# A change to a kernel

A Trainium2 kernel in raw Bass. Each change is traced through the code before it is run; then its result is given, and at the end why.

## The inputs

From the reference program:

~~~python
kernel_name = 'mk_xattn_seq_d2_seqx_r2_97a2a7'
~~~

The reference program's inputs, by name, type and shape:

~~~text
x: float32 [8, 512, 640]
ctx_2048: float32 [8, 77, 1024]
fside_S_0: float32 [512]
L0_xattn_Wq: float32 [640, 640]
L0_xattn_Wk: float32 [640, 1024]
L0_xattn_Wv: float32 [640, 1024]
L0_xattn_Wk_ip: float32 [640, 1024]
L0_xattn_Wv_ip: float32 [640, 1024]
L0_xattn_Wo: float32 [640, 640]
L0_xattn_bo: float32 [640]
L1_xattn_W_q: float32 [640, 640]
L1_xattn_W_k: float32 [1024, 640]
L1_xattn_W_v: float32 [1024, 640]
L1_xattn_W_k_ip: float32 [1024, 640]
L1_xattn_W_v_ip: float32 [1024, 640]
L1_xattn_W_out: float32 [640, 640]
L1_xattn_b_out: float32 [640]
~~~

## The kernel

This version passes the check below. Parts that the changes do not touch are left out, as marked.

~~~python
from contextlib import ExitStack
import concourse.bass as bass
from concourse import mybir
F32 = mybir.dt.float32
F32R = mybir.dt.float32r
I32 = mybir.dt.int32
ALU = mybir.AluOpType
ACT = mybir.ActivationFunctionType
AX = mybir.AxisListType
B, S, C, E_CTX, L = 8, 512, 640, 1024, 77
H = 20
D = C // H
P = 128
N_IP = 4
L_TEXT = L - N_IP
KC = C // P
KE = E_CTX // P
NT = S // P
HG = P // D
G = H // HG
GL = HG * L
SCALE = float(D) ** -0.5
SEM_SCALE = 0.5
EPS = 1e-12
WIN = 96
WIN_IP = WIN + HG * N_IP
E_PAD = WIN - L + 1
E_ROW = NT * GL + E_PAD
TOK = B * L
SLOTS = 10
RSQRT_MAGIC = 0x5F3759DF - (1 << 22)
NEWTON_STEPS = 3
PASSES = ((0, 0), (0, 1), (1, 0))
def program(nc, xT, ctxT, mask, L0_WqT, L0_WkT, L0_WvT, L0_WoT, L0_bo, L1_Wq, L1_Wk, L1_Wv, L1_Wkip, L1_Wvip,
            L1_Wo, L1_bo, outT):
    x1T = nc.dram_tensor("x1T", (B, C, S), F32, kind="Internal").ap()
    keys = [nc.dram_tensor(f"keys{i}", (B, P, 2, G, L), F32, kind="Internal").ap() for i in range(2)]
    values = [nc.dram_tensor(f"values{i}", (TOK, C), F32, kind="Internal").ap() for i in range(2)]
    values_ip = nc.dram_tensor("values_ip", (B * N_IP, C), F32, kind="Internal").ap()
    gram = nc.dram_tensor("gram", (B, L, L), F32, kind="Internal").ap()
    split_weights = [nc.dram_tensor(f"split_weights{i}", (P, 2, KC, C), F32, kind="Internal").ap() for i in range(2)]
    with ExitStack() as ctx:
        sb = lambda name, shape, dt: ctx.enter_context(nc.sbuf_tensor(name, shape, dt))
        wq_hl = sb("wq_hl", [P, 2, KC, C], F32R)
        wo_hl = sb("wo_hl", [P, 2, KC, C], F32R)
        with ExitStack() as early:
            craw = early.enter_context(nc.sbuf_tensor("craw", [P, KE, TOK], F32))
        x_hl = sb("x_hl", [P, 2, KC, S], F32R)
        context_block(nc, ctxT, [L0_WkT, L0_WvT, L1_Wkip, L1_Wvip, L1_Wk, L1_Wv],
                      {"wq0": L0_WqT, "wo0": L0_WoT, "wq1": L1_Wq, "wo1": L1_Wo}, xT[0], keys, values, values_ip, gram,
# ... lines 51 to 53 left out
def context_block(nc, ctxT, weights, later_weights, x0, keys, values, values_ip, gram, split_weights, wq_hl, wo_hl, x_hl, craw):
    K0, V0, KIP, VIP, K1, V1 = range(6)
    TB = -(-TOK // P)
    NB_H = B // 2
    HALF = NB_H * L
    NIP = B * N_IP
    KM = (G + 1) // 2
    VC = C // 2
    BANKS = 6
    K_RING = 3
# ... lines 64 to 71 left out
    for i, chunk in enumerate(chunks):
        loads += chunks[i + 1:i + 2] + beside.get(chunk, [])
    k_parts = lambda load: ((0, KE // 2), (KE // 2, KE)) if load in chunks else ((0, KC // 2 + 1), (KC // 2 + 1, KC))
    ctx_parts = [(0, 0, KE // 2), (0, KE // 2, KE), (1, 0, KE)]
    with ExitStack() as ctx:
        sb = lambda name, shape, dt=F32: ctx.enter_context(nc.sbuf_tensor(name, shape, dt))
        ps = lambda name, shape: ctx.enter_context(nc.psum_tensor(name, shape, F32))
        sem = lambda name: ctx.enter_context(nc.semaphore(name))
        chl = sb("chl", [P, 2, KE, TOK], F32R)
        cip = sb("cip", [P, 2, KE, NIP], F32R)
        cipsq = sb("cipsq", [P, KE, NIP])
        raw = [sb(f"raw{i}", [P, KC * C]) for i in range(2)]
        whl = [sb(f"whl{i}", [P, 2, KE, KM * P], F32R) for i in range(2)]
        kst = [sb(f"kst{i}", [P, 2, HALF], F32R) for i in range(K_RING)]
# ... lines 86 to 112 left out
        def units_of(chunk):
            j, c0, n = chunk
            if j in (K0, K1):
                return [(j, m, h) for h in range(2) for m in range(c0 // P, (c0 + n) // P)]
            return [(j, t, c0) for t in range(1 if j in (KIP, VIP) else TB)]
# ... lines 118 to 126 left out
        def read_out(u):
            if u in kindex:
                return k_lo, kindex[u] + 1
            if u[0] == KIP:
                return kip_cp[kip_engine(u)], 1
            return v_cp[vindex[u] % 2], vindex[u] // 2 + 1
        def raw_view(load, q):
            if load in chunks:
                return raw[q % 2][:, 0:KE * load[2]].rearrange("p (k c) -> p k c", k=KE)
            n = S if load == X0 else C
            return raw[q % 2][:, 0:KC * n].rearrange("p (k c) -> p k c", k=KC)
        def split_target(load):
            if load in chunks:
                return whl[chunks.index(load) % 2][:, :, :, 0:load[2]]
            return {WQ1: wq_hl, WO1: wo_hl, X0: x_hl, WQ0: wq_hl, WO0: wo_hl}[load][:]
# ... lines 142 to 144 left out
            def load(q, what, ks=None):
                if what in chunks:
                    j, c0, n = what
                    src = weights[j][:, c0:c0 + n]
                else:
                    src = x0 if what == X0 else later_weights[what]
                dst, src = raw_view(what, q), src.rearrange("(k p) c -> p k c", p=P)
                return pool.dma_start(dst, src) if ks is None else pool.dma_start(dst[:, ks[0]:ks[1]], src[:, ks[0]:ks[1]])
            def load_ctx(i):
                h, k0, k1 = ctx_parts[i]
                pool.dma_start(craw[:, k0:k1, h * HALF:(h + 1) * HALF],
                               ctxT.rearrange("(k p) t -> p k t", p=P)[:, k0:k1, h * HALF:(h + 1) * HALF]).then_inc(ctx_in[i], 16)
# ... lines 157 to 176 left out
            def store_k(u):
                i = kindex[u]
                j, m, h = u
                sp.wait_ge(k_lo, i + 1)
                sp.wait_ge(k_hi, i + 1)
                for hl in range(2):
                    sp.dma_start(keys[0 if j == K0 else 1][h * NB_H:(h + 1) * NB_H, :, hl, m, :].rearrange("b p l -> p b l"),
                                 kst[i % K_RING][:, hl, :].bitcast(F32).rearrange("p (b l) -> p b l", l=L)).then_inc(k_out[i % K_RING], 16)
            def store_v(u):
                e, i = vindex[u] % 2, vindex[u] // 2
                j, t, c0 = u
                n = rows_of(j, t)
                sp.wait_ge(v_cp[e], i + 1)
                dst = values_ip if j == VIP else values[0 if j == V0 else 1][t * P:t * P + n, :]
                sp.dma_start(dst[:, c0:c0 + VC], vst[e][i % 2][0:n, :]).then_inc(v_out[e][i % 2], 16)
# ... lines 192 to 215 left out
        def _(act):
            def split_ctx(i):
                h, k0, k1 = ctx_parts[i]
                at = slice(h * HALF, (h + 1) * HALF)
                act.wait_ge(ctx_in[i], 16)
                nc.scalar.activation(chl[:, 0, k0:k1, at], craw[:, k0:k1, at], ACT.Copy).then_inc(c_hi, 1)
            def split(q, part):
                what = loads[q]
# ... lines 224 to 260 left out
            def split_both(what):
                for part in range(2):
                    split(loads.index(what), part)
            for i, chunk in enumerate(chunks):
                for what in chunks[i + 1:i + 2]:
                    split_both(what)
                for n, u in enumerate(units_of(chunk)):
                    if n == 3:
                        for what in beside.get(chunk, []):
                            split_both(what)
                    if u in kindex or u[0] == KIP and kip_engine(u) == 0 or u in vindex and vindex[u] % 2 == 0:
                        evac(u)
                if chunk == v0b:
# ... lines 274 to 281 left out
        def _(dve):
            def split_ctx(i):
                h, k0, k1 = ctx_parts[i]
                at = slice(h * HALF, (h + 1) * HALF)
                dve.wait_ge(c_hi, i + 1)
                nc.vector.tensor_tensor(chl[:, 1, k0:k1, at], craw[:, k0:k1, at], chl[:, 0, k0:k1, at].bitcast(F32),
                                        ALU.subtract).then_inc(c_lo, 1)
            def split(q, part):
                what = loads[q]
                dve.wait_ge(w_hi, 2 * q + part + 1)
                k0, k1 = k_parts(what)[part]
                w = split_target(what)
                nc.vector.tensor_tensor(w[:, 1, k0:k1], raw_view(what, q)[:, k0:k1], w[:, 0, k0:k1].bitcast(F32),
                                        ALU.subtract).then_inc(w_lo, 1)
# ... lines 296 to 326 left out
            def split_both(what):
                for part in range(2):
                    split(loads.index(what), part)
            for i, chunk in enumerate(chunks):
# ... lines 331 to 340 left out
                for n, u in enumerate(units_of(chunk)):
                    if n == 3:
                        for what in beside.get(chunk, []):
                            split_both(what)
                    if u in kindex or u[0] == KIP and kip_engine(u) == 1 or u in vindex and vindex[u] % 2 == 1:
                        evac(u)
                if chunk == k0b:
# ... lines 348 to 361 left out
        def _(pe):
            for chunk in chunks:
                j, c0, n_cols = chunk
                q, w = loads.index(chunk), whl[chunks.index(chunk) % 2]
                for u in units_of(chunk):
# ... lines 367 to 369 left out
                    if i >= BANKS:
                        pe.wait_ge(*read_out(units[i - BANKS]))
                    if chunk == chunks[0] and u[2] == 1 or j == KIP:
                        pe.wait_ge(c_lo, len(ctx_parts))
                    if j == KIP:
# ... lines 375 to 414 left out
def attention_block(nc, xs, split_weights, bias, keys, values, mask, values_ip, gram, wq_hl, wo_hl, x_hl):
    PV_LAG = (6, 7)
    NEWTON = 4 * NEWTON_STEPS
    keys_of = lambda layer: (L, L_TEXT)[layer]
    row_parts = lambda n: [slice(0, n)] if n == L else [slice(0, n - 1), slice(n - 1, n)]
    PARTS = len(row_parts(L_TEXT))
    with ExitStack() as ctx:
        sb = lambda name, shape, dt=F32: ctx.enter_context(nc.sbuf_tensor(f"a_{name}", shape, dt))
        ps = lambda name, shape: ctx.enter_context(nc.psum_tensor(f"a_{name}", shape, F32))
        sem = lambda name: ctx.enter_context(nc.semaphore(f"a_{name}"))
# ... lines 425 to 431 left out
        ident = sb("ident", [P, P])
        bias_c = sb("bias_c", [P, 2, KC])
        mask_c = sb("mask_c", [P, NT])
        row_max = sb("row_max", [P, 2 * HG])
# ... lines 436 to 454 left out
        g_ps = ps("g_ps", [P, NT, WIN])
        w1_in = [sem(f"w1_in{c}") for c in range(KC)]
        small_in = sem("small_in")
        zeroed, keys_zeroed, ident_0, consts, ones_set = sem("zeroed"), sem("keys_zeroed"), sem("ident_0"), sem("consts"), sem("ones_set")
# ... lines 459 to 462 left out
        val_in = sem("val_in")
        x_hi, x_lo = sem("x_hi"), sem("x_lo")
        qp_ready, op_ready = sem("qp_ready"), sem("op_ready")
        q_hi, q_lo = sem("q_hi"), sem("q_lo")
        s_ready, max_done, sub_done, exp_done = sem("s_ready"), sem("max_done"), sem("sub_done"), sem("exp_done")
        den_done, rden_done, prob_done = sem("den_done"), sem("rden_done"), sem("prob_done")
        t_ready, t_copied = sem("t_ready"), sem("t_copied")
        pv_ready, o_hi, o_lo = sem("pv_ready"), sem("o_hi"), sem("o_lo")
        y_out = sem("y_out")
        att_done = sem("att_done")
# ... lines 473 to 480 left out
        def schedule(engine, half):
            half(0, 0, 0, None, 0)
            with engine.Fori(0, (B - 2) // 2) as pair:
                half(2 * pair + 1, 1, 0, 0, 0)
                half(2 * pair + 2, 0, 0, 0, 0)
            half(B - 1, 1, 0, 0, 1)
            half(B, 0, 1, 0, 1)
            with engine.Fori(0, (B - 2) // 2) as pair:
                half(2 * pair + B + 1, 1, 1, 1, 1)
                half(2 * pair + B + 2, 0, 1, 1, 1)
            half(2 * B - 1, 1, 1, 1, None)
            half(2 * B, 0, None, 1, None)
        def of(n, parity, cur, prev, slot, lag, count, stride=1, layers=(0, 1)):
            for back in range(2):
                i, rest = divmod(slot + SLOTS * back - lag, stride)
                layer = prev if back else cur
                if rest == 0 and 0 <= i < count and layer in layers:
                    return n - back, parity ^ back, i, layer
            return None
        def s_unit(*a):
            return of(*a, lag=1, count=2 * G)
        def t_unit(*a):
            return of(*a, lag=4, count=2 * G)
        def pv_unit(*a):
            return of(*a, lag=PV_LAG[0], count=G, stride=2, layers=(0,)) or ip_pv_unit(*a)
        def ip_pv_unit(*a):
            return of(*a, lag=PV_LAG[1], count=G, stride=2, layers=(1,))
        def norm_unit(*a):
            return of(*a, lag=6, count=G, stride=2, layers=(1,))
        def first(m, i=0):
            return isinstance(m, int) and m == 0 and i == 0
        def ring_count(m, par, k):
            return 8 * KC * (m - par) + 16 * ((par * KC + k) // 2 + 1)
        def x_count(m, par, k):
            return ring_count(m, par, k) - 16 * ((KC + 1 - (par * KC + k) % 2) // 2)
        def load_x(sp, m, k, layer, par):
            i = (m - 1) * KC + k
            ring = (par * KC + k) % 2
            if layer == 1:
                sp.wait_ge(out_done[ring], ring_count(m - B, par, k) if isinstance(m, int) else 8 * B * G)
            if not (isinstance(m, int) and i < 2):
                sp.wait_ge(x_hi, i - 1)
                sp.wait_ge(x_lo, i - 1)
            sp.dma_start(xraw[ring][:], xs[layer][m - B * layer, k]).then_inc(x_in[ring], 16)
        def load_res(sp, m, par, c, layer):
            ring = (par * G + c) % 2
            if c >= 2:
                sp.wait_ge(y_out, m * G + c - 1)
            sp.dma_start(res[ring][:], xs[layer][m - B * layer, c]).then_inc(res_in[ring], 16)
        def store_out(sp, m, par, c, layer):
            sp.wait_ge(y_out, m * G + c + 1)
            ring = (par * G + c) % 2
            sp.dma_start(xs[layer + 1][m - B * layer, c], outs[ring][:]).then_inc(out_done[ring], 16)
        def load_w1(sp, i, c):
            sp.wait_ge((qp_ready, op_ready)[i], G * (B - 1) + c + 1)
            cols = slice(c * P, (c + 1) * P)
            sp.dma_start((wq_hl, wo_hl)[i][:, :, :, cols].bitcast(F32), split_weights[i][:, :, :, cols]).then_inc(w1_in[c], 16)
        def load_keys(sp, m, g, layer):
            for j in range(HG):
                rows = slice(j * D, (j + 1) * D)
                sp.dma_start(key_bd[rows, :, g, j * L:(j + 1) * L].bitcast(F32),
                             keys[layer][m - B * layer, rows, :, g, :]).then_inc(key_in[g], 16)
        def load_gram(sp, r):
            for rows in row_parts(L_TEXT):
                sp.dma_start(gm[rows, 0:L], gram[r, rows]).then_inc(gm_in, 16)
        def load_values(sp, m, layer):
            b = m - B * layer
            if isinstance(m, int) and m == B:
                sp.dma_start(val[L_TEXT:L, :], val[WIN - N_IP:WIN, :]).then_inc(val_in, 16)
            for rows in row_parts(keys_of(layer)):
                sp.dma_start(val[rows, :], values[layer].rearrange("(b l) c -> b l c", l=L)[b, rows]).then_inc(val_in, 16)
            if layer == 1:
                vip = values_ip.rearrange("(b n) (g j d) -> b n g j d", n=N_IP, j=HG, d=D)
                for j in range(HG):
                    rows = slice(WIN + j * N_IP, WIN + (j + 1) * N_IP)
                    sp.dma_start(val[rows, :].rearrange("p (g j d) -> p g j d", j=HG, d=D)[:, :, j, :],
                                 vip[b, :, :, j, :]).then_inc(valip_in, 16)
        def values_count(m, layer):
            return 16 * (m + 1) if layer == 0 else 16 * (B + 1) + 16 * PARTS * (m - B + 1)
        def pair_view(u):
            m, par, i, layer = u
            g, tp = divmod(i, 2)
            return e_v[g][:, 2 * tp:2 * tp + 2, :, 0:keys_of(layer)]
        def split_x_lo(pool, n, k, par):
            i = (n - 1) * KC + k
            pool.wait_ge(x_hi, i + 1)
            nc.gpsimd.tensor_tensor(x_hl[:, 1, k, :], xraw[(par * KC + k) % 2][:], x_hl[:, 0, k, :].bitcast(F32),
                                    ALU.subtract).then_inc(x_lo, 1)
        def normalise(pool, m, par, i, layer):
            pool.wait_ge(rden_done, 10 * m + i + 1)
            r = den[:, 1, :].rearrange("p (t h) -> p t h", h=HG)
            v = pair_view((m, par, i, layer))
            nc.gpsimd.tensor_tensor(v, v, r.unsqueeze(3).to_broadcast([P, 2, HG, keys_of(layer)]), ALU.mult).then_inc(prob_done, 1)
        def pip_rows(m, mp, g, layer, two):
            return (pT[(mp * G + g) % 2][WIN:WIN_IP, 2 * two:2 * two + 2, :],
                    o_ps[WIN:WIN_IP, :].unsqueeze(1).to_broadcast([HG * N_IP, 2, S]))
# ... lines 577 to 600 left out
        def _(sp):
# ... lines 602 to 609 left out
            sp.dma_start(mask_c[:], mask).then_inc(small_in, 16)
            def half(n, par, cur, prev, nxt):
                has_cur, has_prev, more = cur is not None, prev is not None, nxt is not None
                for slot in range(SLOTS):
                    if slot == 4 and prev == 1 and cur == 1:
                        sp.wait_ge(g_ready, 20 * (n - B))
                        load_gram(sp, n - B)
                    if slot in (3, 4) and has_prev:
                        load_res(sp, n - 1, 1 - par, slot - 3, prev)
                    if slot in (3, 4) and more:
                        load_x(sp, n + 1, slot - 3, nxt, 1 - par)
                    if slot == 1 and has_prev and has_cur:
                        sp.wait_ge(s_ready, 10 * n)
                        load_keys(sp, n, G - 1, cur)
                    if has_cur and more and slot in (3, 5, 7, 9):
                        g = (slot - 3) // 2
                        sp.wait_ge(s_ready, 10 * n + 2 * g + 2)
                        load_keys(sp, n + 1, g, nxt)
                    if slot == 5 and has_prev and has_cur:
                        sp.wait_ge(pv_ready, G * n)
                        load_values(sp, n, cur)
                    if slot >= 5 and more and slot < 8:
                        load_x(sp, n + 1, slot - 3, nxt, 1 - par)
                    if isinstance(n, int) and n == B - 1 and 3 <= slot < 3 + KC:
                        load_w1(sp, 0, slot - 3)
                    if isinstance(n, int) and n == B and slot > G:
                        load_w1(sp, 1, slot - G - 1)
                    if slot >= 6 and has_prev:
                        store_out(sp, n - 1, 1 - par, slot - 6, prev)
                    if slot >= 5 and slot < 8 and has_prev:
                        load_res(sp, n - 1, 1 - par, slot - 3, prev)
                if isinstance(n, int) and n == B:
                    load_w1(sp, 1, KC - 1)
                if has_prev:
                    store_out(sp, n - 1, 1 - par, G - 1, prev)
            schedule(sp, half)
            for r in range(2):
                sp.wait_ge(out_done[r], 16 * (2 * B * G // 2))
        @block.gpsimd
        def _(pool):
# ... lines 650 to 657 left out
            nc.gpsimd.memset(e[:, :, NT * GL:E_ROW], 0.0).then_inc(consts, 1)
            def half(n, par, cur, prev, nxt):
                for slot in range(SLOTS):
                    a = (n, par, cur, prev, slot)
                    if u := norm_unit(*a):
                        refine_norm(pool, *u)
                    if u := s_unit(*a):
                        normalise(pool, *u)
                    if (u := of(*a, lag=6, count=G, stride=2, layers=(0,))) and isinstance(u[0], int) and u[0] == B - 1:
                        pool.wait_ge(t_ready, 10 * u[0] + 2 * u[2] + 2)
                        nc.gpsimd.memset(e_v[u[2]][:, :, :, L_TEXT:L], 1.0).then_inc(ones_set, 1)
                    if slot >= 5 and nxt is not None:
                        split_x_lo(pool, n + 1, slot - 5, 1 - par)
            schedule(pool, half)
        @block.scalar
        def _(act):
            def split_x_hi(n, k, par):
                ring = (par * KC + k) % 2
                act.wait_ge(x_in[ring], x_count(n, par, k))
                if k == 0:
                    act.wait_ge(qp_ready, G * n)
                nc.scalar.activation(x_hl[:, 0, k, :], xraw[ring][:], ACT.Copy).then_inc(x_hi, 1)
            def half(n, par, cur, prev, nxt):
                has_cur, has_prev, more = cur is not None, prev is not None, nxt is not None
                for slot in range(SLOTS):
                    a = (n, par, cur, prev, slot)
                    ipu = ip_pv_unit(*a)
                    if not ipu and (u := pv_unit(*a)):
                        evac_o(*u)
                    u = t_unit(*a)
# ... lines 688 to 695 left out
                    if ipu:
                        act.wait_ge(it_ready, G * (ipu[0] - B) + ipu[2] + 1)
                        nc.scalar.activation(*pip_rows(*ipu, 0), ACT.Copy).then_inc(it_copied[0], 1)
                    if v := s_unit(*a):
                        m, mp, i, layer = v
                        act.wait_ge(sub_done, 10 * m + i + 1)
                        if layer == 1:
                            g, tp = divmod(i, 2)
# ... lines 704 to 720 left out
            def copy_dot(m, mp, i, layer, hh):
                g, hp = divmod(i, 2)
                r = m - B
                act.wait_ge(prod_done, 20 * r + 2 * i + hh + 1)
                if hp == 0 and hh == 0 and not (isinstance(r, int) and G * r + g < 2):
                    act.wait_ge(ip_step, 5 * (G * r + g - 2) + 1)
                nc.scalar.activation(dot[(mp * G + g) % 2][:, 2 * hp + hh], prod[hh][:, :, L_TEXT:L], ACT.Copy).then_inc(dot_done, 1)
            def evac_o(m, mp, g, layer):
                act.wait_ge(pv_ready, G * m + g + 1)
                nc.scalar.activation(o_hl[mp][:, 0, g, :], o_ps[:], ACT.Copy).then_inc(o_hi, 1)
            schedule(act, half)
        @block.vector
        def _(dve):
            for g in range(G):
                nc.vector.memset(key_bd[:, :, g].bitcast(F32), 0.0).then_inc(keys_zeroed, 1)
            def split_o_lo(m, mp, g, layer):
                dve.wait_ge(o_hi, G * m + g + 1)
                nc.vector.tensor_tensor(o_hl[mp][:, 1, g, :], o_ps[:], o_hl[mp][:, 0, g, :].bitcast(F32),
                                        ALU.subtract).then_inc(o_lo, 1)
            def softmax_front(m, mp, i, layer):
                g, tp = divmod(i, 2)
                LT = keys_of(layer)
                src = s_ps[:, :, 0:GL].rearrange("p b (h l) -> p b h l", l=L)[:, :, :, 0:LT]
                mx = row_max[:].rearrange("p (t h) -> p t h", h=HG)
                dve.wait_ge(s_ready, 10 * m + i + 1)
                nc.vector.tensor_reduce(mx, src, AX.X, ALU.max).then_inc(max_done, 1)
                dve.wait_ge(max_done, 10 * m + i + 1)
                nc.vector.tensor_tensor(pair_view((m, mp, i, layer)), src, mx.unsqueeze(3).to_broadcast([P, 2, HG, LT]),
                                        ALU.subtract).then_inc(sub_done, 1)
            def key_sums(m, mp, i, layer):
                c = 10 * m + i + 1
                dve.wait_ge(exp_done, c)
                nc.vector.tensor_reduce(den[:, 0, :].rearrange("p (t h) -> p t h", h=HG), pair_view((m, mp, i, layer)),
                                        AX.X, ALU.add).then_inc(den_done, 1)
            def key_sums_inverse(m, mp, i, layer):
                c = 10 * m + i + 1
                if not (isinstance(m, int) and c == 1):
                    dve.wait_ge(prob_done, c - 1)
                dve.wait_ge(den_done, c)
                nc.vector.reciprocal(den[:, 1, :], den[:, 0, :]).then_inc(rden_done, 1)
            def context_norm(m, mp, i, layer, hh):
                g, hp = divmod(i, 2)
                h = 2 * hp + hh
                r = m - B
                c = 20 * r + 2 * i + hh + 1
                dve.wait_ge(g_ready, c)
                if hp == 0 and hh == 0 and not (isinstance(r, int) and G * r + g < 2):
                    dve.wait_ge(newton, NEWTON * (G * r + g - 1))
                if not (isinstance(r, int) and c < 3):
                    dve.wait_ge(norm_done, c - 2)
                    dve.wait_ge(dot_done, c - 2)
                nc.vector.tensor_tensor(prod[hh][:], g_ps[:, :, 0:L], e_v[g][:, :, h, :], ALU.mult).then_inc(prod_done, 1)
                dve.wait_ge(prod_done, c)
                nc.vector.tensor_reduce(norm2[(mp * G + g) % 2][:, h, :], prod[hh][:, :, 0:L_TEXT], AX.X, ALU.add).then_inc(norm_done, 1)
            def norm_seed(m, mp, g, layer):
                two = (mp * G + g) % 2
                r = m - B
                c = 3 * (G * r + g)
                dve.wait_ge(norm_done, HG * (G * r + g) + HG)
                nc.vector.tensor_scalar(norm2[two][:], norm2[two][:], EPS * EPS, 0.5, ALU.max, ALU.mult).then_inc(seed_step, 1)
                if not (isinstance(r, int) and G * r + g < 2):
                    dve.wait_ge(dotn_done, G * r + g - 1)
                dve.wait_ge(seed_step, c + 1)
                nc.vector.tensor_scalar(y[two][:].bitcast(I32), norm2[two][:].bitcast(I32), 1, None,
                                        ALU.arith_shift_right).then_inc(seed_step, 1)
                dve.wait_ge(seed_step, c + 2)
                nc.vector.tensor_scalar(y[two][:].bitcast(I32), y[two][:].bitcast(I32), -1.0, float(RSQRT_MAGIC),
                                        ALU.mult, ALU.add).then_inc(seed_step, 1)
            def ip_front(m, mp, g, layer):
                two = (mp * G + g) % 2
                r = m - B
                c = 5 * (G * r + g)
                dve.wait_ge(dotn_done, G * r + g + 1)
                dve.wait_ge(att_done, 10 * r + 2 * g + 2)
                for t in range(NT):
                    last = nc.vector.scalar_tensor_tensor(out=fused[:, t], in0=att[:, g, t], scalar=SCALE, in1=dot[two][:, :, t, :],
                                                          op0=ALU.mult, op1=ALU.add)
                last.then_inc(ip_step, 1)
                dve.wait_ge(ip_step, c + 1)
                nc.vector.tensor_reduce(ip_max[:], fused[:], AX.X, ALU.max).then_inc(ip_step, 1)
                dve.wait_ge(ip_step, c + 2)
                nc.vector.tensor_tensor(fused[:], fused[:], ip_max[:].unsqueeze(3).to_broadcast([P, NT, HG, N_IP]),
                                        ALU.subtract).then_inc(ip_step, 1)
            def ip_back(m, mp, g, layer):
                r = m - B
                c = 5 * (G * r + g)
                k = 2 * (G * r + g)
                dve.wait_ge(ip_exp, G * r + g + 1)
                nc.vector.tensor_reduce(ip_den[:], fused[:], AX.X, ALU.add).then_inc(ip_step, 1)
                dve.wait_ge(ip_step, c + 4)
                nc.vector.reciprocal(ip_den[:], ip_den[:]).then_inc(ip_step, 1)
                dve.wait_ge(ip_step, c + 5)
                nc.vector.tensor_tensor(ip_den[:], ip_den[:], mask_c[:].unsqueeze(2).to_broadcast([P, NT, HG]),
                                        ALU.mult).then_inc(pip_done, 1)
                dve.wait_ge(pip_done, k + 1)
                if not first(r, g):
                    dve.wait_ge(it_ready, G * r + g)
                nc.vector.tensor_tensor(pip[:, :, WIN:WIN_IP].rearrange("p t (h n) -> p t h n", n=N_IP), fused[:],
                                        ip_den[:].unsqueeze(3).to_broadcast([P, NT, HG, N_IP]),
                                        ALU.mult).then_inc(pip_done, 1)
            def half(n, par, cur, prev, nxt):
                has_cur, has_prev, more = cur is not None, prev is not None, nxt is not None
                for slot in range(SLOTS):
                    a = (n, par, cur, prev, slot)
                    ipu = ip_pv_unit(*a)
                    if u := of(*a, lag=5, count=2 * G, layers=(1,)):
                        context_norm(*u, 1)
                    if u := norm_unit(*a):
                        norm_seed(*u)
                    su = s_unit(*a)
                    if su:
                        softmax_front(*su)
                    if not ipu and (u := pv_unit(*a)):
                        split_o_lo(*u)
                    if ipu:
                        dve.wait_ge(it_copied[0], G * (ipu[0] - B) + ipu[2] + 1)
                        nc.vector.tensor_copy(*pip_rows(*ipu, 1)).then_inc(it_copied[1], 1)
                    if su:
                        key_sums(*su)
                    if u := of(*a, lag=4, count=2 * G, layers=(1,)):
                        context_norm(*u, 0)
                    if su:
                        key_sums_inverse(*su)
                    if ipu:
                        split_o_lo(*ipu)
                    if v := norm_unit(*a):
                        ip_front(*v)
                    if slot < G and has_cur:
                        dve.wait_ge(q_hi, G * n + slot + 1)
                        nc.vector.tensor_tensor(q_hl[:, 1, slot, :], proj_ps[slot % 2][:], q_hl[:, 0, slot, :].bitcast(F32),
                                                ALU.subtract).then_inc(q_lo, 1)
                    if slot >= G and has_prev:
                        m, mp, c = n - 1, 1 - par, slot - G
                        ring = (mp * G + c) % 2
                        dve.wait_ge(op_ready, G * m + c + 1)
                        dve.wait_ge(res_in[ring], ring_count(m, mp, c))
                        if isinstance(m, int) and m == 0 and c == 0:
                            dve.wait_ge(small_in, 16 * 3)
                        if not (isinstance(m, int) and m == 0 and c < 2):
                            dve.wait_ge(out_done[ring], ring_count(m, mp, c) - 16)
                        nc.vector.scalar_tensor_tensor(out=outs[ring][:], in0=proj_ps[slot % 2][:],
                                                       scalar=bias_c[:, prev, c:c + 1], in1=res[ring][:], op0=ALU.add, op1=ALU.add).then_inc(y_out, 1)
                    if v := norm_unit(*a):
                        ip_back(*v)
            schedule(dve, half)
        @block.tensor
        def _(pe):
            def scores(m, mp, i, layer):
                g, tp = divmod(i, 2)
                c = 10 * m + i
                pe.wait_ge(q_lo, G * m + g + 1)
                if tp == 0:
                    pe.wait_ge(key_in[g], 16 * HG * (m + 1))
                if layer == 1 and not first(m - B, i):
                    pe.wait_ge(att_done, c - 10 * B)
                elif not first(m, i):
                    pe.wait_ge(sub_done, c)
                for b in range(2):
                    t = 2 * tp + b
                    for a, w in PASSES:
                        mm = nc.tensor.matmul(s_ps[:, b, 0:GL], q_hl[:, a, g, t * P:(t + 1) * P], key_bd[:, w, g, :],
                                              start=(a == w == 0), stop=(a == 1))
                mm.then_inc(s_ready, 1)
            def transposes(m, mp, i, layer):
                g, hp = divmod(i, 2)
                c = 10 * m + i
                if hp == 0:
                    pe.wait_ge(prob_done, 10 * m + 2 * g + 2)
                    if isinstance(m, int) and m == B:
                        pe.wait_ge(ones_set, g + 1 if g < 2 else G)
                if not (isinstance(m, int) and c == 0):
                    pe.wait_ge(t_copied, c)
                if first(m, i):
                    pe.wait_ge(consts, 4)
                for hh in range(2):
                    for t in range(NT):
                        at = t * GL + (2 * hp + hh) * L
                        mm = nc.tensor.transpose(t_ps[0:WIN, hh, t * P:(t + 1) * P], e[:, g, at:at + WIN], ident[:])
                mm.then_inc(t_ready, 1)
            def gram_product(m, mp, i, layer, hh):
                g, hp = divmod(i, 2)
                r = m - B
                c = 20 * r + 2 * i + hh
                if hh == 0:
                    pe.wait_ge(t_copied, 10 * m + i + 1)
                    if i == 0:
                        pe.wait_ge(gm_in, 16 * PARTS * (r + 1))
                if not first(r, c):
                    pe.wait_ge(prod_done, c)
                buf = pT[(mp * G + g) % 2]
                for t in range(NT):
                    mm = nc.tensor.matmul(g_ps[:, t, :], buf[0:WIN, 2 * hp + hh, t * P:(t + 1) * P], gm[0:WIN, :],
                                          start=(t == 0), stop=(t == NT - 1), skip_group_check=True)
                mm.then_inc(g_ready, 1)
            def transpose_ip(m, mp, g, layer):
                pe.wait_ge(pip_done, 2 * (G * (m - B) + g) + 2)
                pe.wait_ge(o_lo, G * m + g)
                for t in range(NT):
                    mm = nc.tensor.transpose(o_ps[0:WIN_IP, t * P:(t + 1) * P], pip[:, t, :], ident[:])
                mm.then_inc(it_ready, 1)
            def values_product(m, mp, g, layer):
                pe.wait_ge(t_copied, 10 * m + 2 * g + 2)
                if g == 0:
                    pe.wait_ge(val_in, values_count(m, layer))
                if layer == 1:
                    if g == 0:
                        pe.wait_ge(valip_in, 16 * HG * (m - B + 1))
                    for engine in range(2):
                        pe.wait_ge(it_copied[engine], G * (m - B) + g + 1)
                elif not first(m, g):
                    pe.wait_ge(o_lo, G * m + g)
                buf = pT[(mp * G + g) % 2]
                rows = (WIN, WIN_IP)[layer]
                for h in range(HG):
                    at = g * P + h * D
                    mm = nc.tensor.matmul(o_ps[h * D:(h + 1) * D, :], val[0:rows, at:at + D], buf[0:rows, h, :],
                                          start=True, stop=True, tile_position=(0, h * D))
                mm.then_inc(pv_ready, 1)
            def project(bank, w, rhs, c, ks, k_of=KC):
                for k in ks:
                    for a, b in PASSES:
                        mm = nc.tensor.matmul(bank[:], w[:, a, k, c * P:(c + 1) * P], rhs[:, b, k, :],
                                              start=(k == 0 and a == b == 0), stop=(k == k_of - 1 and a == 1))
                return mm
            def half(n, par, cur, prev, nxt):
                has_cur, has_prev, more = cur is not None, prev is not None, nxt is not None
                for slot in range(SLOTS):
                    a = (n, par, cur, prev, slot)
                    ipu = ip_pv_unit(*a)
                    if not ipu and (u := pv_unit(*a)):
                        values_product(*u)
                    tu = t_unit(*a)
                    gu = tu if tu and tu[3] == 1 else None
                    if tu:
                        transposes(*tu)
                    if u := s_unit(*a):
                        scores(*u)
                    q, o = slot < G and has_cur, slot >= G and has_prev
                    bank = proj_ps[slot % 2]
                    if q:
                        if slot == 0:
                            if not first(n):
                                pe.wait_ge(x_lo, KC * n)
                        if isinstance(n, int) and n == B:
                            pe.wait_ge(w1_in[slot], 16)
                        if slot >= 2:
                            pe.wait_ge(q_lo, G * n + slot - 1)
                        args = (bank, wq_hl, x_hl, slot)
                        ready = qp_ready
                    elif o:
                        if slot == G:
                            pe.wait_ge(o_lo, G * n - prev)
                        if slot < G + 2:
                            if has_cur:
                                pe.wait_ge(q_lo, G * n + slot - 1)
                        else:
                            pe.wait_ge(y_out, G * (n - 1) + slot - G - 1)
                        if prev == 1:
                            pe.wait_ge(w1_in[slot - G], 32)
                        args = (bank, wo_hl, o_hl[1 - par], slot - G)
                        ready = op_ready
                    at = (KC + 1) // 2
                    if q or o:
                        project(*args, range(1))
                    if ipu:
                        transpose_ip(*ipu)
                    if q or o:
                        project(*args, range(1, at))
                    if gu:
                        gram_product(*gu, 0)
                    if ipu:
                        values_product(*ipu)
                    if q or o:
                        if o and slot == G and prev == 1:
                            project(*args, range(at, KC - 1))
                            if gu:
                                gram_product(*gu, 1)
                            pe.wait_ge(o_lo, G * n)
                            at = KC - 1
                        project(*args, range(at, KC)).then_inc(ready, 1)
                    if gu and not (o and slot == G and prev == 1):
                        gram_product(*gu, 1)
            schedule(pe, half)
def kernel(**inputs):
    import numpy as np
    import concourse.bacc as bacc
    from concourse.bass_utils import run_bass_kernel_spmd
    a = {k: np.asarray(v) for k, v in inputs.items()}
    arrays = {
        "xT": a["x"].transpose(0, 2, 1),
        "ctxT": a["ctx_2048"].reshape(TOK, E_CTX).T,
        "mask": a["fside_S_0"].reshape(NT, P).T,
        "L0_WqT": a["L0_xattn_Wq"].T,
        "L0_WkT": a["L0_xattn_Wk"].T,
        "L0_WvT": a["L0_xattn_Wv"].T,
        "L0_WoT": a["L0_xattn_Wo"].T,
        "L0_bo": a["L0_xattn_bo"].reshape(KC, P).T,
        "L1_Wq": a["L1_xattn_W_q"],
        "L1_Wk": a["L1_xattn_W_k"],
        "L1_Wv": a["L1_xattn_W_v"],
        "L1_Wkip": a["L1_xattn_W_k_ip"],
        "L1_Wvip": a["L1_xattn_W_v_ip"],
        "L1_Wo": a["L1_xattn_W_out"],
        "L1_bo": a["L1_xattn_b_out"].reshape(KC, P).T,
    }
    arrays = {k: np.ascontiguousarray(v) for k, v in arrays.items()}
    nc = bacc.Bacc("TRN2", target_bir_lowering=False, num_devices=1)
    args = {k: nc.dram_tensor(k, v.shape, mybir.dt.from_np(v.dtype), kind="ExternalInput").ap() for k, v in arrays.items()}
    out = nc.dram_tensor("outT", (B, C, S), F32, kind="ExternalOutput").ap()
    program(nc, outT=out, **args)
    r = run_bass_kernel_spmd(nc, [arrays], core_ids=[0])
    return r.results[0]["outT"].transpose(0, 2, 1)
~~~

## The check

Each version is built for the chip and then run in the instruction-level simulator with its race detector on. The run must end, and the outputs must be finite and agree with the reference within bounds. A version can fail by a data race, a semaphore race, a deadlock, NaN or inf, wrong values, a read of memory that it has not written, or a refusal by the build. The simulator fills memory that was never written with NaN and refuses most reads of bytes that still belong to an earlier tile.

## Change 1, to the kernel above

~~~diff
--- before.py
+++ after.py
@@ -953,16 +953,17 @@
                     gu = tu if tu and tu[3] == 1 else None
                     if tu:
                         transposes(*tu)
-                    if u := s_unit(*a):
-                        scores(*u)
+                    su = s_unit(*a)
                     q, o = slot < G and has_cur, slot >= G and has_prev
                     bank = proj_ps[slot % 2]
                     if q:
                         if slot == 0:
                             if not first(n):
-                                pe.wait_ge(x_lo, KC * n)
+                                pe.wait_ge(x_lo, KC * n - 1)
                         if isinstance(n, int) and n == B:
                             pe.wait_ge(w1_in[slot], 16)
+                        if slot == 1 and has_prev:
+                            pe.wait_ge(sub_done, 10 * n)
                         if slot >= 2:
                             pe.wait_ge(q_lo, G * n + slot - 1)
                         args = (bank, wq_hl, x_hl, slot)
@@ -979,26 +980,33 @@
                             pe.wait_ge(w1_in[slot - G], 32)
                         args = (bank, wo_hl, o_hl[1 - par], slot - G)
                         ready = op_ready
-                    at = (KC + 1) // 2
+                    late_scores = su and su[2] == 0 and q
+                    if su and not late_scores:
+                        scores(*su)
                     if q or o:
                         project(*args, range(1))
+                    if late_scores:
+                        scores(*su)
                     if ipu:
                         transpose_ip(*ipu)
                     if q or o:
-                        project(*args, range(1, at))
+                        project(*args, range(1, 3))
                     if gu:
                         gram_product(*gu, 0)
+                    if q or o:
+                        project(*args, range(3, KC - 1))
                     if ipu:
                         values_product(*ipu)
+                    last_values = o and slot == G and prev == 1
+                    if last_values:
+                        if gu:
+                            gram_product(*gu, 1)
+                        pe.wait_ge(o_lo, G * n)
+                    if q and slot == 0 and not first(n):
+                        pe.wait_ge(x_lo, KC * n)
                     if q or o:
-                        if o and slot == G and prev == 1:
-                            project(*args, range(at, KC - 1))
-                            if gu:
-                                gram_product(*gu, 1)
-                            pe.wait_ge(o_lo, G * n)
-                            at = KC - 1
-                        project(*args, range(at, KC)).then_inc(ready, 1)
-                    if gu and not (o and slot == G and prev == 1):
+                        project(*args, range(KC - 1, KC)).then_inc(ready, 1)
+                    if gu and not last_values:
                         gram_product(*gu, 1)
             schedule(pe, half)
 def kernel(**inputs):
~~~

### Trace

1. Hunks in order, all in the tensor-engine `half`.
 - (a) `if u := s_unit(*a): scores(*u)` is removed before the waits. `su = s_unit(*a)` remains.
 - (b) The slot 0 wait changes from `x_lo >= KC*n` to `KC*n - 1`.
 - (c) New wait at slot 1: `sub_done >= 10*n` if `has_prev`.
 - (d) `scores` now runs after the slot's waits and before `project(range(1))`. If `su[2] == 0 and q`, it runs after `project(range(1))`. It touches `s_ps`, `q_hl`, `key_bd`.
 - (e) `at` is gone. The pieces are k=0, k=1..2, `gram_product` 0, k=3, `values_product`, k=4.
 - (f) For `o and slot == G and prev == 1`, `gram_product(*gu, 1)` and `o_lo >= G*n` still stand before k=4.
 - (g) A second wait, `x_lo >= KC*n`, stands before k=4 of slot 0.

2. Which unit is late? `s_unit` has lag 1. At slot 1, `slot + 0 - 1 = 0` gives i=0 of the current sample. At slot 0, only `back=1` fits: 0+10-1=9, unit 9 of n-1. So `late_scores` holds only at slot 1 with `has_cur`. In half 2B, `cur` is None, so `q` is false and unit 9 of 2B-1 takes the ordinary branch. Every unit is issued exactly once.

3. Does x_lo 5n-1 cover k=0..3? `split_x_lo(n, k)` has i=(n-1)*5+k, waits `x_hi >= i+1`, then increments `x_lo`. For n=1, k=3 brings the count to 4 = 5*1-1; k=4 brings 5. For n=2 the counts are 9 and 10; for n=15, 74 and 75. Pool is the only incrementer, and k rises with slot. Pool waited for each hi half, so both halves of k=0..3 are written. Slot 0 reads k=4 only in `project(*args, range(KC - 1, KC))`, after `x_lo >= KC*n`. Slots 1..4 follow on the same queue. For n=0 both waits are skipped, as the old one was; that fill comes from the context block and is unchanged.

4. Can the next sample overwrite `x_hl` early? `split_x_hi` with k=0 waits `qp_ready >= G*n` for its target n. That increment is on the last k=4 matmul of slot 4, and the Trainium skill's TensorE page states that matmuls complete in program order. Still safe.

5. Bank `proj_ps[1]` at slot 1: what did the moved `scores(0)` protect? Its previous user is slot 9 of half n-1, read by DVE in the `scalar_tensor_tensor` that increments `y_out`. Formerly `scores(0)` waited for `q_lo >= 5n+1` and `sub_done`/`att_done` ahead of the k=0 matmul with `start=True`. Now k=0 comes first, so only `sub_done >= 10*n` guards it. Count 10n is unit 9 of n-1, whose `softmax_front` runs in DVE slot 0 of half n. The slot 9 read is earlier on DVE; the Trainium skill calls that queue strict FIFO and says the next op does not start until the pipe empties, and the held-start exception there concerns starts. Between the read and the counted subtract there are also a reduce and its `max_done` wait, so the read is finished. In half 1 there was no output in half 0; the bank's last user is q slot 3, whose DVE read is earlier still. ACT's read of it precedes `q_hi`, on which that DVE read waited. In half 0 nothing has used the bank within this block, and slot 0 likewise writes its own bank without a wait.

6. Bank `proj_ps[0]` at slot 0: last reader is DVE slot 8. `scores(9)` is still before k=0. It waits `sub_done >= 10(n-1)+9`, which is unit 8, subtracted in DVE slot 9 after that read. For layer 1 it waits `att_done` instead. The incrementing line is left out; its place under ACT's `sub_done` wait is only partly visible. This ordering is not altered, since `scores(9)` still precedes k=0 in slot 0.

7. Late scores and `s_ps`. Inside `scores`, the waits `q_lo`, `key_in`, `att_done` or `sub_done` are intact. At n=8, `first(0, 0)` makes the layer-1 test false, so `sub_done >= 80` applies. `s_ps` is a separate tensor from `proj_ps`; a group open in another bank is not disturbed, because the Trainium skill's PSUM page limits a `first_mm` clear to its own bank and quadrants. `transpose_ip` already sat between k=0 and k=1 in the same way.

8. `q_hl` reuse. ACT writes `q_hl[..., 4, :]` after `qp_ready` of slot 4; the last old readers, units 8 and 9, are issued before any q projection ends in half n. `key_bd` reloads wait on `s_ready`, still on the last score matmul. Safe.

9. Can moving scores behind the waits close a cycle?
 - Slot 0: `x_lo >= 5n-1` needs Pool slot 8 of half n-1, where `normalise` takes unit 7. Even Pool slot 9 needs only unit 8, whose scores are in PE slot 9. The x load k=4 is in SP slot 7, behind `s_ready` of 10(n-1)+6. ACT's `split_x_hi` calls are left out; the printed Pool loop consumes them by slot 9. Unit 9 is not needed.
 - Slot 0, n=8: `w1_in[0]` is loaded in SP slot 3 of half 7, after `qp_ready >= 36`. Slots 1..4 use loads issued by SP slot 7.
 - Slot 1: `sub_done >= 10n` needs unit 9, scored in PE slot 0. DVE slot 0 before it runs `context_norm` hh=1 for unit 5, whose gram is in PE slot 9.
 - Slots 2..4: `q_lo >= 5n+slot-1` needs DVE slot-2, whose scores are unit slot-3. Slot 3: DVE slot 1 needs unit 0 from PE slot 1.

10. Output slots. Slot 5 with prev=0 waits `o_lo >= 5n`: unit 4's values are in PE slot 4, and DVE slot 4 needs scores unit 3, also PE slot 4. Slot 6 waits `q_lo >= 5n+5`, DVE slot 4. Slot 7 waits `y_out >= 5(n-1)+1`, DVE slot 5, needing scores unit 4 and op slot 5. Slot 9 waits `y_out >= 5(n-1)+3`, DVE slot 7: its residual c=2 is loaded in SP slot 5, and its `out_done` is c=0, stored in SP slot 6. SP slot 6 first loads x with `x_lo >= 5n+2`, Pool slot 6, which needs unit 5 from PE slot 6. SP slot 5's `load_values` needs `pv_ready >= 5n`, PE slot 5 at the latest. None reaches unit 8, the one now held behind the wait. No cycle.

11. k=3 before `values_product`. At slot 5, prev=1, k=3 reads `o_hl` chunk 3 of n-1. The wait `o_lo >= G*n - prev` = 5n-1 counts units 0..3 of that sample. Chunk 4 is read only after `o_lo >= 5n`, which follows the `values_product` of unit 4. At slots 1, 3, 7, 9 the moved piece reads `x_hl` or finished `o_hl`. `project` holds no waits, so it cannot block `values_product`.

12. `pT` reuse: layer 1 `values_product(g)` is at slot 2g+7, and transposes of 2(g+2) at slot 2g+8, so it stays ahead although later within its slot. `transposes` still precedes `scores`, so the softmax write into `e` keeps its order behind `s_ready`. `gram_product` order 0 then 1 and its `prod_done` waits are unchanged.

13. Weighing: operands and engines are unchanged, and the new waits use counters of one incrementing engine each with reachable values. The riskiest new access is the slot 1 k=0 matmul into `proj_ps[1]` before `scores(0)`; `pe.wait_ge(sub_done, 10 * n)` closes it. The next is k=0..3 at `x_lo` 5n-1, closed by the second wait before k=4. The unseen ACT lines leave a small doubt. The forecast is a pass.

Verdict before the run: it passes the check (chance of passing: 92 in 100).

### Result

The version passed the check.

## Why change 1 passed

A near version failed with a data race:

~~~text
PsumBankConflict: PSUM bank conflict (core 0): PE WRITE(a_proj_ps1) and the earlier DVE READ(a_proj_ps1) both use PSUM bank 1, partitions 0-31, and nothing orders them: the earlier instruction is DVE instruction #205 and engine PE is only synchronized with DVE instructions through #204.
[cut]
~~~

From that version to this one:

~~~diff
--- before.py
+++ after.py
@@ -963,4 +963,6 @@
                         if isinstance(n, int) and n == B:
                             pe.wait_ge(w1_in[slot], 16)
+                        if slot == 1 and has_prev:
+                            pe.wait_ge(sub_done, 10 * n)
                         if slot >= 2:
                             pe.wait_ge(q_lo, G * n + slot - 1)
~~~

The weakest place is slot 1. The first `start=True` matmul into `proj_ps[1]` now runs before `scores(0)`, whose waits used to stand ahead of it. The bank's last reader is the DVE `scalar_tensor_tensor` of slot 9 in the previous half.

`pe.wait_ge(sub_done, 10 * n)` keeps this right. Count 10n is unit 9 of sample n-1, subtracted in DVE slot 0 of half n, after that read. A reduce and its `max_done` wait stand between them.

The near version differs only by lacking this wait, and it failed with PE WRITE(a_proj_ps1) against DVE READ(a_proj_ps1), DVE #205 with PE synchronized through #204. The likely pair is that slot 9 read and the `reciprocal` of unit 8 just before it. PE reaches the latter through `x_lo >= KC * n`: Pool's last split follows its `normalise` of unit 8, which waited on `rden_done`. `scores(9)` waits only for unit 8's subtract, which also precedes the read in slot 9.

The deciding rule, from the message, is that PE may not write a PSUM bank while an earlier DVE read of it is unordered. The PSUM page gives the same hazard for one bank and quadrant.

`x_hl` chunk 4 is read only after the second wait, `x_lo >= KC * n`.

On a chip. No chip run of this version is shown, and a pass in the simulator leaves that open.

The trace in hindsight. The forecast was right, and step 5 decided it: it found the bank, the slot 9 reader and the new wait. The near run confirms that the wait is needed.

One phrase there is false: "only `sub_done >= 10*n` guards it". Where `prev == 1`, `gram_product` of unit 6 in PE slot 0 waits `prod_done >= 20r+12`. That is unit 5, hh=1, issued in DVE slot 0 of half n, after the read. In half 1, `scores(9)` already covers the q slot 3 reader. The new wait is therefore decisive from n=2 while the previous sample is layer 0.

Steps 6 and 9 leaned on left-out ACT lines, and step 5 on the unseen `q_hi` increment. The pass settles their race and deadlock doubts in the simulator only.

To carry over. When a matmul that opens a PSUM bank moves ahead of another call, list the waits inside that call. Check that a remaining wait counts, directly or through another engine's own wait, the bank's last reader itself or a compute instruction or drain issued after it on the same engine, not one just before it in the same slot.
